# Working memory of the node-update pieces: single-slot tiles for the first six pieces, finished columns of `xu` and a shared `smalls` tile for the rest, and the tags of the fallback block

A Trainium2 kernel in Tile, reviewed for correctness before it was run.

## The reference

~~~python
import numpy as np
import jax
import jax.numpy as jnp
def _softmax(x, axis=-1):
    return jax.nn.softmax(x, axis=axis)
def _gelu(x):
    return jax.nn.gelu(x, approximate=True)
def _silu(x):
    return jax.nn.silu(x)
def _sigmoid(x):
    return jax.nn.sigmoid(x)
def _layernorm(x, axis=-1, eps=1e-05):
    m = jnp.mean(x, axis=axis, keepdims=True)
    v = jnp.var(x, axis=axis, keepdims=True)
    return (x - m) / jnp.sqrt(v + eps)
def _scatter_add(tgt, idx, src, axis=0):
    return tgt.at[idx].add(src)
def _segment_sum(src, seg, n):
    return jax.ops.segment_sum(src, seg, n)
kernel_name = 'mk_gnn_resnorm_d1_gnn_r8_42d599'
def setup_inputs(seed: int=0):
    np.random.seed(seed)
    _w = jnp.asarray
    def _rec_inputs():
        import jax
        import jax.numpy as jnp
        _gk = jax.random.key(seed)
        x = -0.000202 + 1 * jax.random.normal(jax.random.fold_in(_gk, 1), (6250, 128), jnp.float32)
        src = jax.random.randint(jax.random.fold_in(_gk, 2), (100000,), 0, 6250, jnp.int32)
        dst = jnp.minimum((6250 * jax.random.uniform(jax.random.fold_in(_gk, 3), (100000,)) ** 2.0).astype(jnp.int32), 49999)
        _o = jnp.argsort(dst, stable=True)
        src = src[_o]
        dst = dst[_o]
        return (x, src, dst)
    x, src, dst = _rec_inputs()
    def _L0_gnn_setup():
        import jax, jax.numpy as jnp
        import numpy as np
        N_NODES = 6250
        N_EDGES = 100000
        NODE_DIM = 128
        HIDDEN = 256
        def _glorot(key, shape):
            fan_in, fan_out = (shape[0], shape[1])
            lim = np.sqrt(6.0 / (fan_in + fan_out)).astype(np.float32)
            return jax.random.uniform(key, shape, jnp.float32, -lim, lim)
        key = jax.random.key(seed)
        ks = jax.random.split(key, 12)
        node_features = jax.random.normal(ks[0], (N_NODES, NODE_DIM), jnp.float32)
        edge_index = jax.random.randint(ks[1], (2, N_EDGES), 0, N_NODES, jnp.int64)
        return {'node_features': node_features, 'edge_index': edge_index, 'Wm1': _glorot(ks[2], (2 * NODE_DIM, HIDDEN)), 'bm1': jnp.zeros((HIDDEN,), jnp.float32), 'Wm2': _glorot(ks[3], (HIDDEN, HIDDEN)), 'bm2': jnp.zeros((HIDDEN,), jnp.float32), 'Wm3': _glorot(ks[4], (HIDDEN, NODE_DIM)), 'bm3': jnp.zeros((NODE_DIM,), jnp.float32), 'Wn1': _glorot(ks[5], (2 * NODE_DIM, HIDDEN)), 'bn1': jnp.zeros((HIDDEN,), jnp.float32), 'Wn2': _glorot(ks[6], (HIDDEN, NODE_DIM)), 'bn2': jnp.zeros((NODE_DIM,), jnp.float32)}
    _L0_gnn_all = _L0_gnn_setup()
    _L0_gnn_in = {k: v for k, v in _L0_gnn_all.items() if k in ('Wm1', 'bm1', 'Wm2', 'bm2', 'Wm3', 'bm3', 'Wn1', 'bn1', 'Wn2', 'bn2')}
    del _L0_gnn_all
    return {'x': x, 'src': src, 'dst': dst, 'L0_gnn_Wm1': _L0_gnn_in['Wm1'], 'L0_gnn_bm1': _L0_gnn_in['bm1'], 'L0_gnn_Wm2': _L0_gnn_in['Wm2'], 'L0_gnn_bm2': _L0_gnn_in['bm2'], 'L0_gnn_Wm3': _L0_gnn_in['Wm3'], 'L0_gnn_bm3': _L0_gnn_in['bm3'], 'L0_gnn_Wn1': _L0_gnn_in['Wn1'], 'L0_gnn_bn1': _L0_gnn_in['bn1'], 'L0_gnn_Wn2': _L0_gnn_in['Wn2'], 'L0_gnn_bn2': _L0_gnn_in['bn2']}
def reference(x, src, dst, L0_gnn_Wm1, L0_gnn_bm1, L0_gnn_Wm2, L0_gnn_bm2, L0_gnn_Wm3, L0_gnn_bm3, L0_gnn_Wn1, L0_gnn_bn1, L0_gnn_Wn2, L0_gnn_bn2):
    import jax
    import jax.numpy as jnp
    def _L0_gnn_ref(node_features, edge_index, Wm1, bm1, Wm2, bm2, Wm3, bm3, Wn1, bn1, Wn2, bn2):
        import jax, jax.numpy as jnp
        import numpy as np
        N_NODES = 6250
        N_EDGES = 100000
        NODE_DIM = 128
        HIDDEN = 256
        def _glorot(key, shape):
            fan_in, fan_out = (shape[0], shape[1])
            lim = np.sqrt(6.0 / (fan_in + fan_out)).astype(np.float32)
            return jax.random.uniform(key, shape, jnp.float32, -lim, lim)
        num_nodes = node_features.shape[0]
        row, col = (edge_index[0], edge_index[1])
        msg_in = jnp.concatenate([node_features[row], node_features[col]], axis=-1)
        h = jax.nn.relu(msg_in @ Wm1 + bm1)
        h = jax.nn.relu(h @ Wm2 + bm2)
        messages = h @ Wm3 + bm3
        agg = jax.ops.segment_sum(messages, col, num_segments=num_nodes)
        count = jax.ops.segment_sum(jnp.ones((messages.shape[0],), messages.dtype), col, num_segments=num_nodes)
        agg = agg / jnp.clip(count, 1.0)[:, None]
        node_in = jnp.concatenate([node_features, agg], axis=-1)
        upd = jax.nn.relu(node_in @ Wn1 + bn1) @ Wn2 + bn2
        return node_features + upd
    edge_index = jnp.stack([src, dst])
    x = _layernorm(x + _L0_gnn_ref(x, edge_index, L0_gnn_Wm1, L0_gnn_bm1, L0_gnn_Wm2, L0_gnn_bm2, L0_gnn_Wm3, L0_gnn_bm3, L0_gnn_Wn1, L0_gnn_bn1, L0_gnn_Wn2, L0_gnn_bn2), axis=-1)
    return x
_drawn_inputs = setup_inputs
def setup_inputs(seed=0):
    import zlib
    import numpy as np
    out = dict(_drawn_inputs(seed))
    spreads = {'L0_gnn_bm1': (0.0, 0.79),
     'L0_gnn_bm2': (0.0, 0.382),
     'L0_gnn_bm3': (0.0, 0.382),
     'L0_gnn_bn1': (0.0, 0.1),
     'L0_gnn_bn2': (0.0, 0.1)}
    factors = {}
    for name, (base, spread) in spreads.items():
        noise = np.random.default_rng([zlib.crc32(name.encode()), seed]).standard_normal(out[name].shape)
        drawn = base * np.exp(spread * noise) if base else spread * noise
        out[name] = jnp.asarray(drawn.astype(out[name].dtype))
    for name, factor in factors.items():
        out[name] = (out[name] * factor).astype(out[name].dtype)
    return out
~~~

## The kernel before

This version deadlocked:

~~~text
DeadlockException: Deadlock detected!
Tile xd_18263 (needed by I-18264, InstDMACopy from kernel.py::607) is waiting for a slot of tag 'xd' (without tag= or offset=, a tile's tag is its name) of pool 'wk' (bufs=2); all of that tag's slots are held by xd_17511, xd_18143.
If the tiles on a line above must be live at the same time, raise bufs= for their tag or give some of them another tag.
  line 840, in kernel: with _tile.TileContext(nc) as tc:
~~~

Parts that the change does not touch are left out, as marked.

~~~python
from contextlib import ExitStack
import concourse.bass as bass
import concourse.tile as tile
from concourse import mybir
from concourse.bass import ds
from concourse.masks import make_identity
from concourse._compat import with_exitstack
F32 = mybir.dt.float32
BF16 = mybir.dt.bfloat16
I32 = mybir.dt.int32
AF = mybir.ActivationFunctionType
ALU = mybir.AluOpType
AX = mybir.AxisListType
ENG = mybir.EngineType
PSUM = bass.MemoryType.PSUM
DRAM = bass.MemoryType.DRAM
P = 128
EPS = 1e-5
NONE = 16384
WN = 32
WB = 21
PAIRED = 82
# ... lines 23 to 40 left out
):
    nc = tc.nc
    N, D = x.shape
    E = src.shape[0]
    H = wm1.shape[1]
    HC = H // P
    GT = 4
    GE = GT * P
    NG = -(-E // GE)
    NGF = E // GE
    LAST = E - NGF * GE
    LT = -(-LAST // P)
    NT = -(-N // P)
    NTF = N // P
    NPAD = NT * P
    NQ = 2 * WN
    R = NG // 2
# ... lines 58 to 60 left out
    HP = P // 2
    NW = HP // 3 + 1
    FAR = 2 * WN
    assert (N - 1) + N // 16 * WB + WN + WB < NONE
    assert N - 1 + WB <= NPAD and WB + 1 == NW and N - 1 + NW <= NPAD and WN + NONE < 2 ** 15
    CG = 2
    assert NG % CG == 0 and WB < 256
    const = ctx.enter_context(tc.tile_pool(name="const", bufs=1))
    dram = ctx.enter_context(tc.tile_pool(name="dram", bufs=1, space=DRAM))
    srcT = const.tile([P, NG, GT], I32, name="srcT")
    dloc = const.tile([P, NG, GT], F32, name="dloc")
    tbase = const.tile([P, NG, GT], mybir.dt.int16, name="tbase")
    bases_i = const.tile([P, NG * GT], I32, name="bases_i")
    tilei, sumi = bases_i[0:1, :], bases_i[P // 4:P // 4 + 1, :]
    morei = const.tile([1, NG], I32, name="morei")
    groups_i = const.tile([1, 1], I32, name="groups_i")
    x_sb = const.tile([P, NT, D], F32, name="x_sb")
    xT = const.tile([P, NT * P], F32, name="xT")
    acc = const.tile([P, HC + 1, NPAD], F32, name="acc")
    atab = dram.tile([NT * P, H], F32, name="atab")
    btab = dram.tile([NPAD, 3, H], BF16, name="btab")
    dpad = dram.tile([NG * GE], I32, name="dpad")
    reltab = dram.tile([NG * GE], BF16, name="reltab")
    ident = const.tile([P, P], F32, name="ident")
    make_identity(nc, ident)
    iota_n = const.tile([P, 1, WN], F32, name="iota_n")
    nc.gpsimd.iota(iota_n, pattern=[[0, 1], [1, WN]], base=0, channel_multiplier=0,
                   allow_small_or_imprecise_dtypes=True)
    iota_w = const.tile([P, 1, WN], F32, name="iota_w")
    nc.vector.tensor_copy(iota_w, iota_n)
    nc.vector.memset(iota_n[:, :, WB:], 4.0 * NONE)
    p_i = const.tile([P, 1], I32, name="p_i")
# ... lines 93 to 96 left out
    iota_p = const.tile([P, 1], F32, name="iota_p")
    past = const.tile([P, 1], F32, name="past")
# ... lines 99 to 101 left out
    NB = 4 * P
    HB = NB // 2
    STARTS = [34, 45, 54, 61, 68, 74, 79, 84, 88, 92]
    LATER = [94, 96, 98, 99]
    PIECES = [(b * NB, (b + 1) * NB) for b in range(len(STARTS))]
    PIECES += [(PIECES[-1][1] + k * HB, PIECES[-1][1] + (k + 1) * HB) for k in range(len(LATER))]
    DONE = len(PIECES)
    LATE_MARK = 1024.0
# ... lines 110 to 113 left out
    floor = const.tile([P, 1], F32, name="floor")
# ... lines 115 to 117 left out
    eps = const.tile([P, 1], F32, name="eps")
    nc.vector.memset(eps, EPS)
    PIECE = NPAD // 8
    blank = [acc[:, c, k * PIECE:(k + 1) * PIECE] for c in range(HC) for k in range(8)]
    EARLY = 5
# ... lines 123 to 131 left out
    w2 = const.tile([P, HC, H], F32, name="w2")
    w3 = const.tile([P, HC, D], F32, name="w3")
    b1 = const.tile([P, HC], F32, name="b1")
    b2 = const.tile([P, HC], F32, name="b2")
    nb2 = const.tile([P, 1, H], F32, name="nb2")
    b3 = const.tile([P, 1], F32, name="b3")
    b23 = const.tile([P, 1], F32, name="b23")
    bu1 = const.tile([P, HC], F32, name="bu1")
    wu1 = const.tile([P, 2, H], F32, name="wu1")
    edge = ExitStack()
    ld = edge.enter_context(tc.tile_pool(name="ld", bufs=4, side="right"))
    with tc.tile_pool(name="prep", bufs=1) as prep, tc.tile_pool(
        name="brow", bufs=6
    ) as brow, tc.tile_pool(name="pp", bufs=3, space=PSUM) as pp, tc.tile_pool(
        name="pb", bufs=5, space=PSUM
    ) as pb:
        ones = prep.tile([P, P], F32, name="ones")
        nc.vector.memset(ones, 1.0)
        w1 = prep.tile([P, 2, H], F32, name="w1")
        src_i = prep.tile([R, 2 * GE], I32, name="src_i", tag="src_i")
        dst_i = prep.tile([R, 2 * GE], I32, name="dst_i", tag="dst_i")
        apart = prep.tile([R, 1], F32, name="apart")
# ... lines 154 to 158 left out
        with tc.high_priority():
            nc.scalar.dma_start(w1, wm1.rearrange("(k p) h -> p k h", p=P))
            xb = x[:NTF * P, :].rearrange("(b p i) d -> p b i d", p=P, i=4)
            for i0 in (0, 2):
                nc.sync.dma_start(x_sb[:, i0:i0 + 2, :], xb[:, 0, i0:i0 + 2])
            def load_x(b0, b1, behind=None):
                t0, t1 = 4 * b0, 4 * b1
                if behind is not None:
# ... lines 167 to 187 left out
        dst_f = prep.tile([R, 2, GE], F32, name="dst_f")
        nc.vector.tensor_copy(dst_f.rearrange("r s e -> r (s e)"), dst_i)
        RT = 2 * GT
        RW = RT + 2
        lm = prep.tile([R, RW, 1], F32, name="lm")
        least = lm[:, :RT, 0]
        most = prep.tile([R, RT], F32, name="most")
        real = prep.tile([R, 2, GE], F32, name="real", tag="dst_i")
# ... lines 196 to 198 left out
        pair = prep.tile([R, RT // 2, 1], F32, name="pair")
# ... lines 200 to 204 left out
        src_f = prep.tile([R, 2, GT, 2, P // 2], F32, name="src_f", tag="dst_i")
        for s in range(2):
            nc.vector.tensor_copy(src_f[:, s], src_i[:, s * GE:(s + 1) * GE].rearrange("r (h u q) -> r u h q", h=2, u=GT))
        span_i = prep.tile([R, RT], I32, name="span_i")
# ... lines 209 to 212 left out
        lowest = prep.tile([R, 1], F32, name="lowest")
        nc.vector.tensor_reduce(lowest, least, AX.X, ALU.min)
        nc.vector.tensor_scalar(lowest, lowest, floor[:R], LATE_MARK, op0=ALU.is_lt, op1=ALU.mult)
        more = prep.tile([R, RT], F32, name="more")
# ... lines 217 to 219 left out
        SLOT, SLOTS = 2 * 3 * H // 2, 7
# ... lines 221 to 231 left out
        BLOCKS = -(-NT // 4)
        BEHIND = 5
        INDICES = 9
        LATE = BLOCKS - 5
        SHARED = BLOCKS - 6
# ... lines 237 to 248 left out
        def products(t0, m, k):
            pbt = pb.tile([P, 2, H], F32, name="pbt")
# ... lines 251 to 254 left out
        def a_table(t0):
            m = min(2, NT - t0)
            pbt = products(t0, m, 0)
            rows = brow.tile([P, 2, H], F32, name="at", bufs=7)
# ... lines 259 to 265 left out
        def b_table(t0):
# ... lines 267 to 270 left out
            rest = brow.tile([P, 2, H], F32, name="rest", bufs=4)
            nc.scalar.copy(bt[:, :m, 0], pbt[:, :m])
            nc.vector.tensor_sub(rest[:, :m], pbt[:, :m], bt[:, :m, 0])
            unfinished.append((t0, m, bt, rest))
            if len(unfinished) > 1 or t0 < 4 * LATE:
                b_terms()
        def b_terms():
            t0, m, bt, rest = unfinished.pop(0)
            if t0 < 4 * LATE:
                nc.gpsimd.tensor_copy(bt[:, :m, 1], rest[:, :m])
            else:
                nc.scalar.copy(bt[:, :m, 1], rest[:, :m])
            shared = t0 < 4 * SHARED and t0 % 4
            (nc.gpsimd if shared else nc.vector).tensor_sub(bt[:, :m, 2], rest[:, :m], bt[:, :m, 1])
            due.append((rows_of(btab, t0, m), bt[:, :m]))
        def turn(t0):
            m = min(4, NT - t0)
            w = min(m * P, N - t0 * P)
            pt = pp.tile([P, 4 * P], F32, name="pt", tag="pp")
# ... lines 290 to 293 left out
        diag = prep.tile([R, RW, R], F32, name="diag", tag="src_i")
        nc.vector.tensor_tensor(diag, ident[:R, :R].rearrange("p (o r) -> p o r", o=1).to_broadcast([R, RW, R]),
                                lm.to_broadcast([R, RW, R]), op=ALU.mult)
        base = prep.tile([P, R, RT], F32, name="base")
        def starts():
            for k, n in ((0, GT), (GT, GT), (RT, 2)):
                spread = pp.tile([P, GT, R], F32, name="spread", tag="pp")[:, :n]
# ... lines 301 to 304 left out
                more_w = prep.tile([1, NG], F32, name="more_w", tag="src_i")
                nc.vector.tensor_copy(more_w.rearrange("p (r w) -> p r w", w=2), spread[0:1].rearrange("p w r -> p r w"))
            nc.vector.tensor_copy(morei, more_w)
            nc.vector.tensor_scalar(morei, morei, int(LATE_MARK) - 1, None, op0=ALU.bitwise_and)
            most_more = prep.tile([1, 1], F32, name="most_more")
            nc.vector.tensor_reduce(most_more, more_w, AX.X, ALU.max)
            nc.vector.tensor_scalar(groups_i, most_more, 1.0, float(NG), op0=ALU.min, op1=ALU.mult)
        def tile_bases():
            nc.scalar.copy(tbase.rearrange("p (r s) j -> p r (s j)", s=2), base)
            nc.scalar.copy(tilei, base[0:1].rearrange("p r w -> p (r w)"))
            far = prep.tile([P, NG, GT], F32, name="far", tag="src_i")
            nc.vector.tensor_scalar(far, dloc, float(WB), float(FAR), op0=ALU.is_ge, op1=ALU.mult)
            nc.vector.tensor_add(dloc, dloc, far)
            low = prep.tile([P, PAIRED * RT // 2, 1], F32, name="low", tag="low")
            both = base[:, :PAIRED].rearrange("p r (q k) -> p (r q) k", k=2)
            nc.vector.tensor_tensor(low, both[:, :, 0:1], both[:, :, 1:2], op=ALU.min)
            nc.vector.tensor_scalar_min(low, low, float(NPAD - WN))
            nc.vector.tensor_tensor(both, both, low.to_broadcast([P, PAIRED * RT // 2, 2]), op=ALU.subtract)
            own = dloc[:, :2 * PAIRED].rearrange("p g j -> p (g j)")
            nc.vector.tensor_add(own, own, base[:, :PAIRED].rearrange("p r w -> p (r w)"))
            one = slice(P // 4, P // 4 + 1)
            nc.vector.tensor_copy(sumi[:, :2 * PAIRED * GT].rearrange("p (q k) -> p q k", k=2),
                                  low[one].to_broadcast([1, PAIRED * RT // 2, 2]))
            nc.vector.tensor_copy(sumi[:, 2 * PAIRED * GT:], base[one, PAIRED:].rearrange("p r w -> p (r w)"))
        def columns(s):
            ps = pp.tile([P, GT, R], F32, name="ps", tag="pp")
            pd = pp.tile([P, GT, R], F32, name="pd", tag="pp")
# ... lines 332 to 339 left out
        def x_part(b, bank, engines):
            n0, n1 = 4 * b * P, min(4 * b * P + 4 * P, N)
            for c, eng in zip((1, 0), engines):
                pxu = bank().rearrange("p t h -> p (t h)")[:, :n1 - n0]
                i = 4 if b < BLOCKS - 1 else 1
                x_matmuls.append(nc.tensor.matmul(
                    pxu.rearrange("p (n i) -> p i n", i=i), wu1[:, 0, c * P:(c + 1) * P],
                    xT[:, n0:n1].rearrange("p (i n) -> p i n", i=i), start=True, stop=True))
                if eng is nc.scalar:
                    nc.scalar.activation(xu[c][:, n0:n1], pxu, AF.Identity, bias=bu1[:, c:c + 1])
                else:
                    nc.vector.tensor_scalar(xu[c][:, n0:n1], pxu, bu1[:, c:c + 1], None, op0=ALU.add)
                yield
        def whole(steps):
            for _ in steps:
                pass
        def bank_pb():
            return pb.tile([P, 2, H], F32, name="pxu", tag="pbt")
        X_BEHIND, X_FIRST, X_LATER = [0, 1, 2, 3, 4, 5, 6, 7, 8, 11], 9, {20: 10, 24: 12}
        assert sorted(X_BEHIND + [X_FIRST, *X_LATER.values()]) == list(range(BLOCKS))
        def chunk(c):
            db = ld.tile([P, CG, GE // 2], BF16, name="db", bufs=2)
            edges = reltab.rearrange("(o g h e) -> o g h e", o=1, h=2, e=GE // 2)[:, c * CG:(c + 1) * CG]
            for h in range(2):
                nc.scalar.dma_start(db[h * HP:(h + 1) * HP], edges[:, :, h].to_broadcast([HP, CG, GE // 2]))
            return db
        chunks = {}
        warm = pp.tile([P, 4 * P], F32, name="warm", tag="pp")
# ... lines 368 to 372 left out
        X_LOADS = {0: (4, 6), 1: (6, 8), 3: (8, 10), 5: (10, 12)}
        assert NTF == 48 and BLOCKS == 13
        nc.vector.tensor_copy(blank[0][:R, :1], dst_f[:, 0, :1])
        blank.append(acc[:, HC, SLOTS * SLOT:])
        def b_block(j):
            for t0 in range(4 * j, min(4 * j + 4, NT), 2):
                b_table(t0)
        for i in range(BLOCKS):
            if i in X_LOADS:
                load_x(*X_LOADS[i], behind=i)
                if X_LOADS[i][1] == BLOCKS - 1:
                    nc.sync.dma_start(x_sb[:N - NTF * P, NTF, :], x[NTF * P:, :])
            for n, t0 in enumerate(range(4 * i, min(4 * i + 4, NT), 2)):
                if n == (i == 0) and i + 1 < BLOCKS:
                    turn(4 * i + 4)
                a_table(t0)
            b_stores()
            for _ in range(2 if i < BEHIND else i in (BEHIND, BEHIND + 4)):
                nc.gpsimd.memset(blank.pop(0), 0.0)
            if i == BEHIND + 1:
                weights(i)
# ... lines 394 to 398 left out
            if i == BLOCKS - 1:
                tile_bases()
                nc.gpsimd.tensor_scalar(nb2, nb2, -1.0, None, op0=ALU.mult)
            if i >= BEHIND:
                b_block(i - BEHIND)
# ... lines 404 to 407 left out
        with tc.manual_schedule(engines={ENG.DVE}):
            for n, j in enumerate(range(BLOCKS - BEHIND, BLOCKS)):
                if n < 4:
                    whole(x_part(behind.pop(0), bank_pb, (nc.scalar, (nc.scalar, nc.vector)[n % 2])))
# ... lines 412 to 416 left out
        turns.enter_context(tc.manual_schedule(engines={ENG.DVE}))
        for n, b in enumerate(behind):
            whole(x_part(b, bank_pb, (nc.vector if n >= len(behind) - 2 else nc.scalar, nc.vector)))
        pb3 = pp.tile([P, 1], F32, name="pb3", tag="pp")
        for c in range(HC):
            nc.tensor.matmul(pb3, w3[:, c, :], b2[:, c:c + 1], start=(c == 0), stop=(c == HC - 1))
        nc.vector.tensor_add(b23, b3, pb3)
    late = ctx.enter_context(tc.tile_pool(name="late", bufs=1))
    wu2 = late.tile([P, HC, D], F32, name="wu2")
    bu2 = late.tile([P, 1, D], F32, name="bu2")
# ... lines 427 to 429 left out
    with edge, tc.tile_pool(name="wk", bufs=2) as wk, tc.tile_pool(
        name="p1", bufs=1, space=PSUM
    ) as p1, tc.tile_pool(name="p2", bufs=4, space=PSUM) as p2:
        groups = nc.values_load(
# ... lines 434 to 436 left out
        h2s = [wk.tile([P, GT, H + 1], F32, name=f"h2_{i}", bufs=1) for i in range(NH2)]
        for t in h2s:
            nc.vector.memset(t[:, :, H:], 1.0)
        def bank():
            return p2.tile([P, 2, H], F32, name="bank")
        def flat_bank():
            return bank().rearrange("p t h -> p (t h)")
        MARKS = {("sums", 0): 0, ("second", 2): 1, ("second", 6): 2, ("second", 9): 3, ("second", 12): 4,
                 ("second", 15): 5, ("products", 0): 6, ("products", 8): 7}
        paces = {1: dict(enumerate(x_matmuls[k - len(behind) * 2] for k in (0, 2, 3, 5, 6, 8, 9, 11)))}
        def pace(i, stage, n, matmul):
            if (stage, n) in MARKS:
                paces.setdefault(i, {})[MARKS[stage, n]] = matmul
        def fetch(groups, queues, marks={}):
            rows = ld.tile([P, 2, (GT + 1) * H], F32, name="rows", bufs=2)
            got = []
            for i, ((idx, firsts), queue) in enumerate(zip(groups, queues)):
                ag = rows[:, i, :GT * H].rearrange("p (j h) -> p j h", j=GT)
                for j in range(GT):
                    gather = nc.gpsimd.indirect_dma_start(
                        out=ag[:, j, :], out_offset=None, in_=atab[:, :],
                        in_offset=bass.IndirectOffsetOnAxis(ap=idx[:, j:j + 1], axis=0))
                    mark = marks.get(GT * i + j)
                    if mark is not None:
                        tc.add_manual_dep(
                            gather.ins, mark.ins.name,
                            mybir.DependencyInfo(mybir.DependencyClass.Sync, mybir.DependencyReason.DATA),
                            reason="a gather keeps TensorE's pace")
                bw = rows[:, i, GT * H:].bitcast(BF16).rearrange("p (k h) -> p k h", k=2)
                for t, first in enumerate(firsts):
                    h, k = divmod(t, 2)
                    queue.dma_start(bw[h * HP:(h + 1) * HP, k, :],
                                    btab[ds(first, NW)].rearrange("n c h -> (n c) h")[:HP])
                got.append((ag, bw))
            return got
        def hot(db, dl, iota):
            oht = wk.tile([P, 2, GE // 2], BF16, name="oht")
            nc.vector.tensor_scalar(oht, db, iota_p, None, op0=ALU.is_equal)
            oh = wk.tile([P, 2 * GT, WN], F32, name="oh", bufs=4)
            nc.vector.tensor_tensor(oh, iota.to_broadcast([P, 2 * GT, WN]),
# ... lines 477 to 479 left out
        def hot_wide(db, pb_cols, dl):
            oht = wk.tile([P, 2, GE // 2], BF16, name="oht")
            for k in range(2):
                part = slice(k * P, (k + 1) * P)
                nc.vector.tensor_scalar(oht[:, 0, part], db[:, part], pb_cols[:, k:k + 1], None, op0=ALU.is_equal)
            oh = wk.tile([P, 2 * GT, WN], F32, name="oh", bufs=4)
            nc.vector.tensor_tensor(oh[:, :GT], iota_n.to_broadcast([P, GT, WN]),
# ... lines 487 to 489 left out
        def first_layer(got, ohts, nts, step):
            ph = p1.tile([P, 2, 2, HC, 2 * P], F32, name="ph")
            for i, ((ag, _), nt) in enumerate(zip(got, nts)):
                for c in range(HC):
                    for j in range(GT):
                        for h in range(nt // 2):
                            half = slice(h * HP, (h + 1) * HP)
                            nc.tensor.matmul(ph[:, i, h, c, j * HP:(j + 1) * HP], ag[half, j, c * P:(c + 1) * P],
                                             ident[half, half], is_transpose=True, start=(c == 0 and j == 0),
                                             stop=False, skip_group_check=True)
            for i, ((_, bw), nt) in enumerate(zip(got, nts)):
                for c in range(HC):
                    for k in range(2):
# ... lines 503 to 509 left out
            h1 = wk.tile([P, 2, HC, GE], F32, name="h1")
# ... lines 511 to 525 left out
        def sums(groups):
            pgs = []
            for oh, h2, nt in groups:
                pg = flat_bank()
                for j in range(nt):
                    matmul = nc.tensor.matmul(pg[j * WN:(j + 1) * WN, :H + 1], oh[:, j, :], h2[:, j, :],
                                              start=True, stop=True, skip_group_check=True)
                pgs.append(pg)
            return pgs, matmul
        def pair_sums(groups):
            pg = flat_bank()
            for k in range(2):
                for i, (oh, h2, _) in enumerate(groups):
                    for q in range(2):
                        matmul = nc.tensor.matmul(pg[(2 * i + q) * WN:(2 * i + q + 1) * WN, :H + 1],
# ... lines 541 to 543 left out
        def pair_window(pts, firsts):
            for q, first in enumerate(firsts):
                window = acc[:, :, ds(first, WN)]
                k = q % 2 * WN
                nc.vector.tensor_add(window, window, pts[q // 2][:, 0, :, k:k + WN])
        def part_of(pgs, nts):
            part = wk.tile([P, 2, H + 1], F32, name="part")
            for i, (pg, nt) in enumerate(zip(pgs, nts)):
                nc.scalar.copy(part[:nt * WN, i], pg[:nt * WN, :H + 1])
            return part
        def turned(part, nts):
            halves = 2 if max(nts) > 2 else 1
            pts = [flat_bank()[:, :2 * (HC + 1) * HP].rearrange("p (g c q) -> p g c q", g=2, q=HP)
                   for _ in range(halves)]
            for i, nt in enumerate(nts):
                for c in range(HC + 1):
                    for r in range(nt // 2):
                        half = slice(r * HP, (r + 1) * HP)
                        rows = part[half, i, c * P:(c + 1) * P] if c < HC else part[half, i, H:].to_broadcast([HP, P])
                        nc.tensor.matmul(pts[r][:, i, c, :], rows, ident[half, half], is_transpose=True,
                                         start=True, stop=True, skip_group_check=True)
            return pts
        def add_up(pts, firsts, nts):
            for i, nt in enumerate(nts):
                for j in range(nt):
                    window = acc[:, :, ds(firsts[i][j], WB)]
                    k = j % 2 * WN
                    nc.vector.tensor_add(window, window, pts[j // 2][:, i, :, k:k + WB])
        def load_bases(ap, n, engine, most=N - 1):
            _, firsts = nc.values_load_multi_w_load_instructions(
                ap[:, :n], engines=(engine,), min_val=0, max_val=most,
                skip_runtime_bounds_check_because="the least of a window's destinations, or that "
                "and further windows, held to the nodes")
            return list(firsts)
        def node_block(n0, n1, ends=None):
            w = n1 - n0
            n, r = -(-w // P), min(P, w)
            halves = [(a, min(a + HB, w)) for a in range(0, w, HB)]
            quarters = [(a, min(a + P, w)) for a in range(0, w, P)]
            rc = wk.tile([P, NB], F32, name="rce", bufs=2)
            u = [xu[c][:, n0:n1] for c in range(HC)]
            y, ms = [], []
            def counts(h):
                a, z = halves[h]
                nc.vector.tensor_scalar_max(rc[:, a:z], acc[:, HC, n0 + a:n0 + z], 1.0)
            def inverse(k):
                a, z = quarters[k]
                nc.vector.reciprocal(rc[:, a:z], rc[:, a:z])
            def messages(h):
                a, z = halves[h]
                pm = flat_bank()[:, :z - a]
                for c in range(HC):
                    nc.tensor.matmul(pm, w3[:, c, :], acc[:, c, n0 + a:n0 + z], start=(c == 0), stop=(c == HC - 1))
                nc.vector.scalar_tensor_tensor(pm, acc[:, HC, n0 + a:n0 + z], b23, pm, op0=ALU.mult, op1=ALU.add)
                nc.vector.tensor_mul(rc[:, a:z], pm, rc[:, a:z])
            def hidden(c):
                pu = flat_bank()[:, :w]
                nc.tensor.matmul(pu, wu1[:, 1, c * P:(c + 1) * P], rc[:, :w], start=True, stop=True)
                nc.vector.tensor_add(u[c], pu, u[c])
                nc.scalar.activation(u[c], u[c], AF.Relu)
            def load():
                ms.append(wk.tile([P, 4, 11], F32, name="small", bufs=2)[:r, :n])
                y.append(wk.tile([P, 4, D], F32, name="xd", bufs=2)[:r, :n])
                nc.sync.dma_start(y[0], x[n0:n1, :].rearrange("(t p) d -> p t d", p=r))
            def doubled():
                nc.vector.scalar_tensor_tensor(y[0], y[0], 2.0, bu2[:r].to_broadcast([r, n, D]),
                                               op0=ALU.mult, op1=ALU.add)
            def second(h):
                tiles = range(2 * h, min(2 * h + 2, n))
                po = flat_bank()[:, :HB].rearrange("p (t d) -> p t d", d=D)[:r, :len(tiles)]
                for i, t in enumerate(tiles):
                    for c in range(HC):
                        nc.tensor.matmul(po[:, i, :], u[c][:, t * P:t * P + r], wu2[:, c, :],
                                         start=(c == 0), stop=(c == HC - 1))
                part = y[0][:, tiles[0]:tiles[-1] + 1, :]
                nc.vector.tensor_add(part, part, po)
            def stats(h):
                for i in range(2 * h, min(2 * h + 2, n)):
                    nc.vector.bn_stats(ms[0][:, i, :6], y[0][:, i, :])
            def deviation():
                for i in range(n):
                    nc.vector.bn_aggr(ms[0][:, i, 6:8], ms[0][:, i, :6])
                nc.scalar.activation(ms[0][:, :, 8], ms[0][:, :, 7], AF.Sqrt, bias=eps[:r])
            def shift():
                nc.vector.reciprocal(ms[0][:, :, 9], ms[0][:, :, 8])
                nc.vector.scalar_tensor_tensor(ms[0][:, :, 10], ms[0][:, :, 6], -1.0, ms[0][:, :, 9],
                                               op0=ALU.mult, op1=ALU.mult)
            def finish():
                for i, eng in zip(range(n), ends or [nc.scalar] * n):
                    part, by, to = y[0][:, i, :], ms[0][:, i, 9:10], ms[0][:, i, 10:11]
                    if eng is nc.scalar:
                        eng.activation(part, part, AF.Identity, bias=to, scale=by)
                    else:
                        eng.tensor_scalar(part, part, by, to, op0=ALU.mult, op1=ALU.add)
                if r == P:
                    nc.sync.dma_start(out[n0:n1, :].rearrange("(t p) d -> p t d", p=P), y[0])
                else:
                    m = r // 16 * 16
                    nc.sync.dma_start(out[n0:n0 + m, :], y[0][:m, 0, :])
                    nc.scalar.dma_start(out[n0 + m:n1, :], y[0][m:, 0, :])
            def x_again():
                pt = flat_bank()
                for i in range(n):
                    nc.tensor.matmul(pt[:, i * P:i * P + r], y[0][:, i, :], ident[:r, :r], is_transpose=True,
                                     start=True, stop=True, skip_group_check=True)
                nc.scalar.copy(rc[:, :w], pt[:, :w])
                for c in range(HC):
                    px = flat_bank()[:, :w]
                    nc.tensor.matmul(px, wu1[:, 0, c * P:(c + 1) * P], rc[:, :w], start=True, stop=True)
                    nc.scalar.activation(u[c], px, AF.Identity, bias=bu1[:, c:c + 1])
            if n == 4:
# ... lines 655 to 667 left out
                [(messages, 0)],
                [(doubled,), (hidden, 0)],
                [(hidden, 1)],
                [(second, 0)],
                [(stats, 0), (deviation,)],
                [(shift,), (finish,)],
            ], [(load,), (x_again,)]
        NP = NG // 2
        LAST_PIECE = (PIECES[-1][1], N)
        plan = {}
        def planned(piece, spots, **how):
            for spot, calls in zip(spots, node_block(*piece, **how)[0]):
                plan.setdefault(spot, []).extend(calls)
        def spots(first):
            return [(p, where) for p in range(first, NP + 4) for where in range(2)]
        planning = {first: piece for first, piece in zip(STARTS + LATER, PIECES)}
        planning[NP + 2] = LAST_PIECE
        def node_steps(p, where):
            if where == 0 and p in planning:
                ends = [nc.scalar, nc.gpsimd] if p > NP else None
                planned(planning[p], spots(p), ends=ends)
            for call, *args in plan.pop((p, where), []):
                call(*args)
        assert PAIRED < NP - 2 and STARTS[-1] + 8 <= NP + 2 and LATER[-1] <= NP + 1
        NTS = [GT if g < NGF else LT for g in range(NG)]
        st = {}
        def make_hot(p):
            c, i = divmod(2 * p, CG)
            st[p]["ohts"], st[p]["ohs"] = hot(chunks[c][:, i:i + 2, :], dloc[:, 2 * p:2 * p + 2, :],
                                              iota_w if p < PAIRED else iota_n)
        def summed(p):
            s = st[p]
            groups = [(s["ohs"][i], h2s[i], s["nts"][i]) for i in range(2)]
            return pair_sums(groups) if p < PAIRED else sums(groups)
        def load_firsts(p):
            if p < PAIRED:
                bases = sumi[:, 2 * p * GT:2 * (p + 1) * GT].rearrange("o (q k) -> o q k", k=2)[:, :, 0]
                st[p]["firsts"] = load_bases(bases, GT, ENG.DVE, NPAD - WN)
# ... lines 706 to 712 left out
        for i in range(NP + 5):
            if i == 8:
                late_loads()
                none = wk.tile([16, (NG * GE - E) // 16 + 1], I32, name="none", bufs=1)
                nc.vector.memset(none, NONE)
                nc.sync.dma_start(dpad[E - 16:].rearrange("(p e) -> p e", p=16), none)
                nc.sync.dma_start(dpad[:E].rearrange("(p e) -> p e", p=16), dst.rearrange("(p e) -> p e", p=16))
            if i < NP:
                c = 2 * i // CG + 1
                if 2 * i % CG == 0 and 1 < c < NG // CG:
                    chunks[c] = chunk(c)
                queues = [(nc.sync, ENG.SP), (nc.scalar, ENG.Activation) if i == 0 else (nc.sync, ENG.SP)]
                firsts = [load_bases(tilei[:, g * GT:(g + 1) * GT], NTS[g], eng)
                          for g, (_, eng) in zip((2 * i, 2 * i + 1), queues)]
                st[i] = dict(nts=NTS[2 * i:2 * i + 2])
            p = i - 1
# ... lines 729 to 733 left out
            k = p - 3
            if 0 <= k < NP:
                if k < NP - 2:
                    load_firsts(k)
                pt = turned(st[k]["part"], [GT] if k < PAIRED else st[k]["nts"])
                if k < PAIRED:
                    pair_window(pt, st.pop(k)["firsts"])
                else:
                    add_up(pt, st[k]["firsts"], st.pop(k)["nts"])
            node_steps(p, 0)
            if p in X_LATER:
                whole(x_part(X_LATER[p], bank, (nc.scalar, nc.scalar)))
            if p + 1 < NP:
                make_hot(p + 1)
            if p == 0:
                clear(3)
            if p < NP:
                s = st[p]
                s["h1"] = first_layer(s.pop("got"), s.pop("ohts"), s["nts"], p)
            if i < NP:
                st[i]["got"] = fetch([(srcT[:, 2 * i + k, :], firsts[k]) for k in range(2)], [q for q, _ in queues],
                                     paces.pop(i, {}))
            if p == 0:
                whole(x_part(X_FIRST, bank, (nc.scalar, nc.vector)))
            if 0 <= p - 2 < NP:
                pgs, matmul = summed(p - 2)
                pace(p + 2, "sums", 0, matmul)
                st[p - 2]["part"] = part_of(pgs, [GT] if p - 2 < PAIRED else st[p - 2]["nts"])
            if 0 <= p - 1 < NP:
                s = st[p - 1]
                for j, nt in enumerate(s["nts"]):
                    if p == NP and j == 1:
                        load_firsts(NP - 2)
                        load_firsts(NP - 1)
                    second_layer(s["h1"][:, j], h2s[j], nt, p, j * GT * HC)
                    if j == 0:
                        node_steps(p, 1)
            else:
                node_steps(p, 1)
            if p in (1, 2):
                clear(2)
        assert not st and not slots and not plan
        turns.close()
        order.close()
        with tc.If(groups > 0):
            low = wk.tile([P, PAIRED * GT, 1], mybir.dt.int16, name="low", tag="xd", bufs=2)
            both = tbase[:, :2 * PAIRED].rearrange("p g (q k) -> p (g q) k", k=2)
            nc.vector.tensor_tensor(low, both[:, :, 0:1], both[:, :, 1:2], op=ALU.min)
            nc.vector.tensor_scalar_min(low, low, float(NPAD - WN))
            own = dloc[:, :2 * PAIRED].rearrange("p g (q k) -> p (g q) k", k=2)
            nc.vector.tensor_tensor(own, own, both, op=ALU.subtract)
            nc.vector.tensor_tensor(own, own, low.to_broadcast([P, PAIRED * GT, 2]), op=ALU.add)
            nc.vector.tensor_scalar(dloc, dloc, -float(FAR), None, op0=ALU.add)
            with tc.For_i(0, NG, 1) as g:
                more = nc.values_load(
                    morei[0:1, ds(g, 1)], min_val=0, max_val=N // 16,
                    skip_runtime_bounds_check_because="the difference of two nodes over 16")
                with tc.For_i(0, more, 1):
                    for t, by in ((tilei[0:1, ds(g * GT, GT)], float(WB)), (tbase[:, ds(g, 1), :], float(WB)),
                                  (dloc[:, ds(g, 1), :], -float(WB))):
                        nc.vector.tensor_scalar(t, t, by, None, op0=ALU.add)
                    idx = wk.tile([P, GT], I32, name="idx", bufs=1)
                    nc.vector.tensor_copy(idx, srcT[:, ds(g, 1), :].rearrange("p o j -> p (o j)"))
                    pbc = wk.tile([P, 2], F32, name="pbc", bufs=1)
                    for h in range(2):
                        half = slice(h * HP, (h + 1) * HP)
                        nc.vector.scalar_tensor_tensor(
                            pbc[half], tbase[half, ds(g, 1), 2 * h:2 * h + 2].rearrange("p o k -> p (o k)"),
                            float(N - 1), iota_p[half].to_broadcast([HP, 2]), op0=ALU.min, op1=ALU.add)
                    dl = wk.tile([P, GT], F32, name="dl", bufs=1)
                    nc.vector.tensor_copy(dl, dloc[:, ds(g, 1), :].rearrange("p o j -> p (o j)"))
                    ti = wk.tile([1, GT], I32, name="ti", bufs=1)
                    nc.vector.tensor_scalar_min(ti, tilei[0:1, ds(g * GT, GT)], float(N - 1))
                    got = fetch([(idx, load_bases(ti, GT, ENG.SP))], [nc.sync])
                    db = wk.tile([P, GE // 2], I32, name="dbw", tag="xd", bufs=2)
                    edges = dpad.rearrange("(o g h e) -> o g h e", o=1, h=2, e=GE // 2)
                    for h in range(2):
                        nc.scalar.dma_start(db[h * HP:(h + 1) * HP], edges[:, ds(g, 1), h].rearrange(
                            "o g e -> o (g e)").to_broadcast([HP, GE // 2]))
                    ohts, oh = hot_wide(db, pbc, dl)
                    h1 = first_layer(got, ohts, [GT], NP)
                    second_layer(h1[:, 0], h2s[0], GT, NP, 0)
                    part = part_of(sums([(oh, h2s[0], GT)])[0], [GT])
                    add_up(turned(part, [GT]), [load_bases(ti, GT, ENG.DVE)], [GT])
            for piece in PIECES + [LAST_PIECE]:
                steps, calls = node_block(*piece)
                for call, *args in calls + [one for step in steps for one in step if one[0] is not calls[0][0]]:
                    call(*args)
_INS = ['x', 'src', 'dst', 'L0_gnn_Wm1', 'L0_gnn_bm1', 'L0_gnn_Wm2', 'L0_gnn_bm2', 'L0_gnn_Wm3',
        'L0_gnn_bm3', 'L0_gnn_Wn1', 'L0_gnn_bn1', 'L0_gnn_Wn2', 'L0_gnn_bn2']
_OUTS = [((6250, 128), 'float32')]
def kernel(**inputs):
    import numpy as _np
    import concourse.bacc as _bacc
    import concourse.tile as _tile
    from concourse import mybir as _mybir
    from concourse.bass_utils import run_bass_kernel_spmd as _run
    nc = _bacc.Bacc("TRN2", target_bir_lowering=False, num_devices=1)
    arrays, args = {}, []
    for name in _INS:
        a = _np.ascontiguousarray(inputs[name])
        arrays[f"in_{name}_dram"] = a
        args.append(nc.dram_tensor(f"in_{name}_dram", a.shape, _mybir.dt.from_np(a.dtype), kind="ExternalInput").ap())
    for i, (shape, dtype) in enumerate(_OUTS):
        dt = _mybir.dt.from_np(_np.dtype(dtype))
        args.append(nc.dram_tensor(f"out_{i}_dram", shape, dt, kind="ExternalOutput").ap())
    with _tile.TileContext(nc) as tc:
# ... lines 841 to 845 left out
~~~

## The change

The closing pieces of the node update overlap more than two deep, so two rotating slots for `xd` are not enough. The first six pieces start far apart and keep one slot each of `rce`, `small` and `xd`. Every later piece takes the `xu` columns of a piece six places earlier, which are dead by then: `xu[1]` holds its `rc` and `xu[0]` its reloaded rows, while its statistics go into one of four parts of `smalls`. The fallback under `tc.If` gets its own `low` tile and uses single slots.

~~~diff
--- before.py
+++ after.py
@@ -574,14 +574,14 @@
                 ap[:, :n], engines=(engine,), min_val=0, max_val=most,
                 skip_runtime_bounds_check_because="the least of a window's destinations, or that "
                 "and further windows, held to the nodes")
             return list(firsts)
-        def node_block(n0, n1, ends=None):
+        def node_block(n0, n1, room=None, ends=None):
             w = n1 - n0
             n, r = -(-w // P), min(P, w)
             halves = [(a, min(a + HB, w)) for a in range(0, w, HB)]
             quarters = [(a, min(a + P, w)) for a in range(0, w, P)]
-            rc = wk.tile([P, NB], F32, name="rce", bufs=2)
+            rc = wk.tile([P, NB], F32, name="rce", bufs=1) if room is None else xu[1][:, room * NB:(room + 1) * NB]
             u = [xu[c][:, n0:n1] for c in range(HC)]
             y, ms = [], []
             def counts(h):
                 a, z = halves[h]
@@ -601,10 +601,15 @@
                 nc.tensor.matmul(pu, wu1[:, 1, c * P:(c + 1) * P], rc[:, :w], start=True, stop=True)
                 nc.vector.tensor_add(u[c], pu, u[c])
                 nc.scalar.activation(u[c], u[c], AF.Relu)
             def load():
-                ms.append(wk.tile([P, 4, 11], F32, name="small", bufs=2)[:r, :n])
-                y.append(wk.tile([P, 4, D], F32, name="xd", bufs=2)[:r, :n])
+                if room is None:
+                    ms.append(wk.tile([P, 4, 11], F32, name="small", bufs=1)[:r, :n])
+                    y.append(wk.tile([P, 4, D], F32, name="xd", bufs=1)[:r, :n])
+                else:
+                    free = xu[0][:, room * NB:(room + 1) * NB]
+                    ms.append(smalls[:r, room % 4, :n])
+                    y.append(free.rearrange("p (t d) -> p t d", d=D)[:r, :n])
                 nc.sync.dma_start(y[0], x[n0:n1, :].rearrange("(t p) d -> p t d", p=r))
             def doubled():
                 nc.vector.scalar_tensor_tensor(y[0], y[0], 2.0, bu2[:r].to_broadcast([r, n, D]),
                                                op0=ALU.mult, op1=ALU.add)
@@ -679,14 +684,17 @@
             for spot, calls in zip(spots, node_block(*piece, **how)[0]):
                 plan.setdefault(spot, []).extend(calls)
         def spots(first):
             return [(p, where) for p in range(first, NP + 4) for where in range(2)]
-        planning = {first: piece for first, piece in zip(STARTS + LATER, PIECES)}
-        planning[NP + 2] = LAST_PIECE
+        ROOMS = 6
+        planning = {first: (piece, None if k < ROOMS else k - ROOMS)
+                    for k, (first, piece) in enumerate(zip(STARTS + LATER, PIECES))}
+        planning[NP + 2] = LAST_PIECE, DONE - ROOMS
+        smalls = wk.tile([P, 4, 4, 11], F32, name="smalls", bufs=1)
         def node_steps(p, where):
             if where == 0 and p in planning:
-                ends = [nc.scalar, nc.gpsimd] if p > NP else None
-                planned(planning[p], spots(p), ends=ends)
+                piece, room = planning[p]
+                planned(piece, spots(p), room=room, ends=[nc.scalar, nc.gpsimd] if p > NP else None)
             for call, *args in plan.pop((p, where), []):
                 call(*args)
         assert PAIRED < NP - 2 and STARTS[-1] + 8 <= NP + 2 and LATER[-1] <= NP + 1
         NTS = [GT if g < NGF else LT for g in range(NG)]
@@ -775,9 +783,9 @@
         assert not st and not slots and not plan
         turns.close()
         order.close()
         with tc.If(groups > 0):
-            low = wk.tile([P, PAIRED * GT, 1], mybir.dt.int16, name="low", tag="xd", bufs=2)
+            low = wk.tile([P, PAIRED * GT, 1], mybir.dt.int16, name="low", bufs=1)
             both = tbase[:, :2 * PAIRED].rearrange("p g (q k) -> p (g q) k", k=2)
             nc.vector.tensor_tensor(low, both[:, :, 0:1], both[:, :, 1:2], op=ALU.min)
             nc.vector.tensor_scalar_min(low, low, float(NPAD - WN))
             own = dloc[:, :2 * PAIRED].rearrange("p g (q k) -> p (g q) k", k=2)
@@ -804,9 +812,9 @@
                     nc.vector.tensor_copy(dl, dloc[:, ds(g, 1), :].rearrange("p o j -> p (o j)"))
                     ti = wk.tile([1, GT], I32, name="ti", bufs=1)
                     nc.vector.tensor_scalar_min(ti, tilei[0:1, ds(g * GT, GT)], float(N - 1))
                     got = fetch([(idx, load_bases(ti, GT, ENG.SP))], [nc.sync])
-                    db = wk.tile([P, GE // 2], I32, name="dbw", tag="xd", bufs=2)
+                    db = wk.tile([P, GE // 2], I32, name="dbw", tag="xd", bufs=1)
                     edges = dpad.rearrange("(o g h e) -> o g h e", o=1, h=2, e=GE // 2)
                     for h in range(2):
                         nc.scalar.dma_start(db[h * HP:(h + 1) * HP], edges[:, ds(g, 1), h].rearrange(
                             "o g e -> o (g e)").to_broadcast([HP, GE // 2]))
~~~

## The check

The check is the build for the chip, then a run in the instruction-level simulator with its race detector on. The run must end, and the outputs must be finite and agree with the reference within bounds. The ways it can end:

A. it passes
B. a data race: two accesses to the same memory (SBUF, PSUM or DRAM) that nothing orders, a PSUM bank conflict among them
C. a semaphore race: a wait that different increments can meet, or an increment or clear that is not ordered with a wait and can change what the wait sees
D. deadlock or hang: instructions wait on each other for ever, whether the build finds the cycle, the simulator stops, or the run times out
E. NaN or inf turns up in an output or on the way
F. wrong values: finite, but they differ from the reference by more than the check allows
G. a read of memory that was never written or still holds another tile's data, or an access out of bounds
H. the build refuses the kernel: no space, an operand or instruction that the hardware rules do not allow, or a check of the builder such as low-precision accumulation
I. the chip stops the program with an error

## The review, before the run

**Slots of the first six pieces (deadlock).** Pieces 0 to 5 start at 34, 45, 54, 61, 68 and 74. The tightest gap is 68 to 74, which is 12 spots. DVE is in manual order, so a piece must give up a slot before its successor's first DVE use of that slot.
- `rce` lives from `counts` to `hidden(1)`. With one slot, `hidden(1)` of piece 4 must fall no later than spot (74, 0). In a shared spot the older piece comes first, because `plan.setdefault(spot, []).extend(calls)` appends in order of planning. The four-tile step list is left out. The old build got past piece 10 at 94 with two `rce` slots while piece 8 began at 88. That puts `hidden(1)` at about step 12 or earlier, which fits.
- `xd` is first needed on DVE at `doubled` and is held until `finish`. A gap of 12 spots covers that for a list of about 17 steps, which `STARTS[-1] + 8 <= NP + 2` suggests.
- `small` lives only from `stats` to `finish`, so it is safe.

**Slots at the end.** The old report names three `xd` tiles. Their instruction numbers fit pieces 9, 12 and 13. From piece 6 on, no `rce`, `small` or `xd` slot is requested in the main loop, so that wait is gone.

**Rooms.** `NG` is 196 and `NP` is 98. `DONE` is 14, so pieces 6 to 13 take rooms 0 to 7 and the last piece takes room 8. All nine rooms lie in pieces of 512 columns. Each room's owner should finish about eight trips after it starts:

| room | owner starts, ends about | taken at |
|---|---|---|
| 0 | 34, 42 | 79 |
| 3 | 61, 69 | 92 |
| 5 | 74, 82 | 96 |
| 6 | 79, 87 | 98 |
| 7 | 84, 92 | 99 |
| 8 | 88, 96 | 100 |

The last `x_part` runs at trip 24, and the blocks left until then, 10 and 12, lie outside these rooms. Tile orders the reload DMA after the old readers of the same columns.

**`smalls`: least trust.** The part is `room % 4`. Rooms 3 and 7 share part 3. Piece 9 starts at 92 and piece 13 at 99. Tile keeps program order on shared bytes, so an overlap would give wrong numbers, not a race. Piece 9's `finish` should fall near (100, 0). Piece 13's `stats` can come no earlier than about (100, 0), and there piece 9's calls run first. If the four-tile list were a spot longer and piece 13's list very short, `deviation` would overwrite columns 6 to 8 before piece 9's `shift`. The hidden lists leave this open, though the trip numbers favour safety. The other sharing pairs (0/4, 0/8, 1/5, 2/6, 4/8) are at least two trips apart.

**Fallback.** It calls `node_block(*piece)` with `room=None`. `x_again` rebuilds both halves of `u` before `hidden` reads them, so reused `xu` columns do no harm. Pieces run one after another, so single slots suffice. `dbw` needs 1 KiB in the 2 KiB `xd` slot and ends before the pieces begin.

**Shapes and dtypes.** `free.rearrange("p (t d) -> p t d", d=D)` gives four tiles of 128, cut to `[:r, :n]`. `smalls[:r, room % 4, :n]` is `[r, n, 11]`, as before. `xu` already feeds matmuls against F32 `wu2`, so F32 `rc` and rows fit it.

**Space.** About 4 KiB per partition is released and about 1.4 KiB is added for `smalls` and `low`.

**Uninitialised reads.** The DMA fills all of `y[0]`. Each column of `ms` is written before it is read. `rc` is written by `counts` before `inverse`.

**PSUM, semaphores, numerics.** The change touches no PSUM tile. Tile generates every wait, and the arithmetic is the same.

Chances: A 66%, B 3%, C 1%, D 9%, E 1%, F 13%, G 2%, H 4%, I 1%.

Forecast: A.

## The result

The version produced NaN or inf.

~~~text
output 0 (6250, 128): relative error nan (under 2e-2 is asked for); farthest at (5888, 0): nan for 2.1819283962249756; 46336 of 800000 elements are not finite
~~~

## The repair

A later version passed the same check. Against the failing version:

~~~diff
--- before.py
+++ after.py
@@ -675,22 +675,24 @@
                 [(hidden, 1)],
                 [(second, 0)],
                 [(stats, 0), (deviation,)],
                 [(shift,), (finish,)],
             ], [(load,), (x_again,)]
         NP = NG // 2
         LAST_PIECE = (PIECES[-1][1], N)
         plan = {}
         def planned(piece, spots, **how):
-            for spot, calls in zip(spots, node_block(*piece, **how)[0]):
+            steps = node_block(*piece, **how)[0]
+            assert len(steps) <= len(spots)
+            for spot, calls in zip(spots, steps):
                 plan.setdefault(spot, []).extend(calls)
         def spots(first):
-            return [(p, where) for p in range(first, NP + 4) for where in range(2)]
+            return [(p, where) for p in range(first, NP + 6) for where in range(2)]
         ROOMS = 6
         planning = {first: (piece, None if k < ROOMS else k - ROOMS)
                     for k, (first, piece) in enumerate(zip(STARTS + LATER, PIECES))}
         planning[NP + 2] = LAST_PIECE, DONE - ROOMS
         smalls = wk.tile([P, 4, 4, 11], F32, name="smalls", bufs=1)
         def node_steps(p, where):
             if where == 0 and p in planning:
                 piece, room = planning[p]
                 planned(piece, spots(p), room=room, ends=[nc.scalar, nc.gpsimd] if p > NP else None)
@@ -712,19 +714,19 @@
                 bases = sumi[:, 2 * p * GT:2 * (p + 1) * GT].rearrange("o (q k) -> o q k", k=2)[:, :, 0]
                 st[p]["firsts"] = load_bases(bases, GT, ENG.DVE, NPAD - WN)
                 return
             st[p]["firsts"] = [load_bases(sumi[:, g * GT:(g + 1) * GT], NTS[g], ENG.DVE) for g in (2 * p, 2 * p + 1)]
         slots = list(range(SLOTS))
         def clear(n):
             for _ in range(n):
                 k = slots.pop()
                 nc.vector.memset(acc[:, HC, k * SLOT:(k + 1) * SLOT], 0.0)
-        for i in range(NP + 5):
+        for i in range(NP + 7):
             if i == 8:
                 late_loads()
                 none = wk.tile([16, (NG * GE - E) // 16 + 1], I32, name="none", bufs=1)
                 nc.vector.memset(none, NONE)
                 nc.sync.dma_start(dpad[E - 16:].rearrange("(p e) -> p e", p=16), none)
                 nc.sync.dma_start(dpad[:E].rearrange("(p e) -> p e", p=16), dst.rearrange("(p e) -> p e", p=16))
             if i < NP:
                 c = 2 * i // CG + 1
                 if 2 * i % CG == 0 and 1 < c < NG // CG:
~~~

## Which parts matter

Each of these was run through the same check:

- only the part of the repair at lines 684 to 687 (from `for spot, calls in zip(spots, node_block(*piece, **how)[0]):`) of the failing version: was refused by the build ("AssertionError:  /   line 851, in kernel: kernel_body(tc, *args) /   line 785, in kernel_body: assert not st and not slots and not plan")
- only the part of the repair at lines 721 to 721 (from `for i in range(NP + 5):`) of the failing version: produced NaN or inf, as before

## Why

**The fault.** Steps are handed out by `for spot, calls in zip(spots, node_block(*piece, **how)[0]):`. `zip` stops at the shorter list. When a piece has more steps than spots, its last steps never enter `plan`, and no error is raised.

**The spots.** `NG` is 196, so `NP` is 98. `spots(first)` runs `p` over `range(first, NP + 4)`, which ends at trip 101, with two spots per trip.

| piece | rows | start | spots |
|---|---|---|---|
| 12 | 5632 to 5887 | 98 | 8 |
| 13 | 5888 to 6143 | 99 | 6 |
| `LAST_PIECE` | 6144 to 6249 | 100 | 4 |

**The steps.** These pieces have fewer than four tiles, so they use the list whose end is printed. Six steps are visible, from `[(messages, 0)],` to `[(shift,), (finish,)],`. `messages` multiplies by `rc`, which `counts` and `inverse` must already have filled, and the first visible step holds only `messages`. At least one step therefore stands before it, so the list has seven or more.

Six and four spots are too few. Pieces 13 and last both lose the step that holds `finish`, and `finish` is the only place in the printed code that stores to `out`.

**The message.** Rows 5888 to 6249 are 362 rows, and 362 × 128 = 46336, the count of non-finite elements. The row named is 5888, the first of piece 13. The simulator fills unwritten memory with NaN, so the rows that were never stored read as NaN. Piece 12 came out finite with eight spots, so its list has at most eight steps.

`assert not st and not slots and not plan` could not catch this. A dropped step was never in `plan`.

**Not new.** The version that deadlocked has the same `zip`, the same `NP + 4` and the same starts. It was stopped at build. The change to slots and rooms removed that stop and let the kernel reach the simulator, where the missing stores showed.

**The repair.** Two lines cure it together:
- `range(first, NP + 6)` extends the spots to trip 103, giving piece 13 ten spots and the last piece eight.
- `for i in range(NP + 7):` makes the loop reach `p = 103`, so those spots are executed.

The runs of parts decide this. With only the first part, steps were planned past trip 101 but never popped, and the build refused at `assert not st and not slots and not plan`. With only the longer loop, the steps were still dropped and NaN remained.

`assert len(steps) <= len(spots)` is a guard that turns a silent loss into a build error. By the code it is not needed for the values; a repair without it was not run. With these starts and seven or eight steps, the last piece needs trip 103, so a smaller extension would not do (not run).

**Not settled.** The list may hold seven or eight steps, since its beginning is left out. The rows that stayed NaN imply that the block under `tc.If(groups > 0)` did not run on this data, because it would have stored every piece without `zip`; no run shows this directly.

## On a chip

The fault would do harm on a chip: the store instructions for rows 5888 to 6249 are never emitted on the main path, so those rows of `out` would keep whatever the memory held before. The NaN itself is the simulator's fill and a chip might show finite rubbish instead. This rests on the code; no chip run is shown.

## The review in hindsight

The review quoted `plan.setdefault(spot, []).extend(calls)` to settle the order of calls and passed over the line above it, whose `zip` decides which calls exist at all. Its table row `| 8 | 88, 96 | 100 |` asks only whether the room is free at trip 100, and never whether a piece that starts there can end. It assumed that every step of a piece is planned.

The visible code was enough. From start 100 to `NP + 4` there are four spots, and the printed end of the short list alone has six steps with `finish` in the last. Piece 13 at 99 has six spots, and the visible `messages` needs `counts` and `inverse` from an earlier step, so it too falls short.

Under "Uninitialised reads" the review checked `y`, `ms` and `rc`, but not that every row of `out` is written. E got 1%.

The place it trusted least, the shared parts of `smalls`, was not the cause; the repaired version keeps `room % 4` and passes. Its clearing of the slots agrees with the result, as the build got through to a run.

## What to carry to other kernels

Where a schedule pairs work with time slots through `zip`, count both lists for the latest starters, because the longer one is cut without an error. A closing check that the plan is empty cannot see work that never entered it; compare the lengths when planning. When a change removes a build failure, read the unchanged lines as well, since their results may be checked for the first time. Check that every row of each output has a store that is really emitted, and turn a count of non-finite elements into rows to find which piece lost it.
